# A change to a kernel

A Trainium2 kernel in raw Bass. Each change is traced through the code before it is run; then its result is given, and at the end why.

## The inputs

From the reference program:

~~~python
kernel_name = 'mk_adj_ffn_d1_adj_r2_e00a68'
~~~

The reference program's inputs, by name, type and shape:

~~~text
x: float32 [10000, 128]
adj: float32 [10000, 10000]
L0_gnn_item_feat: float32 [10000, 128]
L0_gnn_W_item: float32 [128, 128]
L0_gnn_b_item: float32 [128]
L0_gnn_W_user: float32 [128, 128]
L0_gnn_b_user: float32 [128]
L0_ffn_gate_w: float32 [128, 8]
L0_ffn_gate_b: float32 [8]
L0_ffn_w1: float32 [8, 128, 512]
L0_ffn_b1: float32 [8, 512]
L0_ffn_w2: float32 [8, 512, 128]
L0_ffn_b2: float32 [8, 128]
~~~

## The kernel

This version passes the check below. Parts that the changes do not touch are left out, as marked.

~~~python
import concourse.bass as bass
from concourse import mybir
from contextlib import ExitStack
P = 128
T = 10000
N = 10000
D = 128
E = 8
F = 512
FC = F // P
C = 1563
EPS = 1e-5
U = 500
NB = T // U
TP = 125
TJ = U // TP
KT = N // P
REST = N - KT * P
CT = 2
# ... lines 20 to 34 stand in the diff
STORE_LAG = 3
PROB, TOKEN, XN, W = 128, 129, 130, 258
NATS = 4
NOWHERE = 1 << 20
# ... lines 39 to 45 stand in the diff
    ALU, ACT, AX = mybir.AluOpType, mybir.ActivationFunctionType, mybir.AxisListType.X
    slots = nc.dram_tensor("slots", (EMPTY + TAIL, W), f32, kind="Internal").ap()
    x_v = x.rearrange("(u p j) d -> u p j d", p=TP, j=TJ)
    out_v = out.rearrange("(u p j) d -> u p j d", p=TP, j=TJ)
    y_all = nc.dram_tensor("y_all", (E, P, CP), f32, kind="Internal").ap()
    def rows_at(first, n):
        rows = slots[bass.ds(first, n * ROWS), :] if type(first) is not int else slots[first:first + n * ROWS, :]
        return rows.rearrange("(k p) w -> p k w", p=ROWS)
    def wait_alone(engine, semaphore, value):
        if type(value) is not int:
            engine.compute_val(value)
        engine.wait_ge(consts_in, 32)
        engine.wait_ge(semaphore, value)
    def stream(ctx, cst, wgt):
        def sb(name, shape, dt=f32):
            return ctx.enter_context(nc.sbuf_tensor(name, shape, dt))
        def pb(name, shape):
            return ctx.enter_context(nc.psum_tensor(name, shape, f32))
        def sem(name):
            return ctx.enter_context(nc.semaphore(name))
        h_hi = sb("h_hi", [P, (KT + 1) * D], f32r)
        h_lo = sb("h_lo", [P, (KT + 1) * D], f32r)
        raw = [sb(f"raw{i}", [P, CT * U]) for i in range(RAW)]
# ... lines 69 to 71 left out
        early = sb("early", [P, max(4 * CT * P, max(GROUPS) * W)])
        itm = [early[:, i * CT * P:(i + 1) * CT * P] for i in range(4)]
        fill = early[0:ROWS, 0:max(GROUPS) * W].rearrange("p (k w) -> p k w", w=W)
        b_part = [sb(f"b_part{i}", [PARTS, D], bf16) for i in range(PARTS)]
        b_left = [sb(f"b_left{i}", [PARTS, D]) for i in range(PARTS - 1)]
        b_sum = [sb(f"b_sum{i}", [PARTS, D]) for i in range(PARTS - 1)]
# ... lines 78 to 85 stand in the diff
        mv2 = sb("mv2", [TP, TJ, 2])
        std1 = sb("std1", [TP, TJ])
        std2 = sb("std2", [TP, TJ])
        rstd1 = sb("rstd1", [TP, TJ])
        rstd2 = sb("rstd2", [TP, TJ])
        xn1 = sb("xn1", [TP, TJ, D])
# ... lines 92 to 100 left out
        prob = sb("prob", [TP, TJ, E])
        cand = sb("cand", [TP, TJ, E])
        cmax = sb("cmax", [TP, TJ])
        onehot = sb("onehot", [TP, TJ, E])
        rowsum = sb("rowsum", [TP, E])
        carry = sb("carry", [TP, E])
        before = sb("before", [TP, TJ, E])
# ... lines 108 to 117 stand in the diff
        ps_r = pb("ps_r", [TP, TJ, D])
        ps_x1 = pb("ps_x1", [P, U])
        ps_x2 = pb("ps_x2", [P, U])
        ps_l = pb("ps_l", [TP, 64])
        ps_h = [pb(f"ps_h{i}", [P, CT * D]) for i in range(2)]
        zeroed, empty_set, fill_set = sem("zeroed"), sem("empty_set"), sem("fill_set")
        carried, tail_ready = sem("carried"), sem("tail_ready")
        raw_full = [sem(f"raw_full{i}") for i in range(RAW)]
        rest_full = sem("rest_full")
        itm_full = [sem(f"itm_full{i}") for i in range(4)]
        x_full = [sem(f"x_full{i}") for i in range(2)]
        hi_ready, lo_ready, chunk_done, user_added = sem("hi_ready"), sem("lo_ready"), sem("chunk_done"), sem("user_added")
# ... lines 130 to 152 stand in the diff
            return raw[c % RAW][:] if c < FULL else raw_rest[:]
        block = ctx.enter_context(nc.Block())
        @block.sync
        def _(sp):
            sp.dma_start(cst[:], const).then_inc(consts_in, 16)
            sp.dma_start(wgt[:], weights).then_inc(consts_in, 16)
# ... lines 159 to 162 left out
            def body(u, par):
                first = type(u) is int and u == 0
                if not (type(u) is int and u < 2):
                    sp.wait_ge(x1_ready, u - 1)
                sp.dma_start(xin[par][:], x_v[u]).then_inc(x_full[par], 16)
                for c in range(FULL):
                    if first:
                        load_item(c)
                    if not (first and c < RAW):
                        sp.wait_ge(lo_ready, u * CHUNKS + (c - RAW + 1))
                    row, at = c * CT // PER_ROW, c * CT % PER_ROW
                    sp.dma_start(raw[c % RAW][:], adj_main[u, row, :, at * U:(at + CT) * U]).then_inc(raw_full[c % RAW], 16)
                    if c == 10:
                        if first:
                            sp.wait_ge(zeroed, 1)
# ... lines 178 to 196 stand in the diff
                    sp.wait_ge(consts_in, 32)
                    tail = sp.value_load(tail_i[0:1, e:e + 1], min_val=0, max_val=EMPTY - TAIL)
                    sp.dma_start(rows_at(tail, max(GROUPS)), fill).then_inc(tails_set, 16)
# ... lines 200 to 210 stand in the diff
            def h_high(c):
                act.wait_ge(h_made, c + 1)
                rows, n, at = (P, CT * D, c * CT * D) if c < FULL else (REST, D, KT * D)
                nc.scalar.activation(h_hi[0:rows, at:at + n], ps_h[c % 2][0:rows, 0:n], ACT.Copy).then_inc(hhi_ready, 1)
            def split_high(u, c):
                if c < FULL:
                    loads = (FULL - c % RAW - 1) // RAW + 1
                    act.wait_ge(raw_full[c % RAW], (u * loads + (c // RAW + 1)) * 16)
                else:
                    act.wait_ge(rest_full, (u + 1) * 16)
                if not (type(u) is int and u == 0 and c < SPLIT):
                    act.wait_ge(chunk_done, u * CHUNKS + (c - SPLIT + 1))
                nc.scalar.activation(a_hi[c % SPLIT][:, 0:tiles(c) * U], source(c), ACT.Copy).then_inc(hi_ready, 1)
            def relu(v, par):
                act.wait_ge(chunk_done, (v + 1) * CHUNKS)
                if not (type(v) is int and v == 0):
                    act.wait_ge(relu_turned, v)
                nc.scalar.activation(rt[:], acc[par][:], ACT.Relu, bias=wgt[:, BUSER:BUSER + 1]).then_inc(relu_ready, 1)
# ... lines 229 to 231 left out
            def std_2(v):
                act.wait_ge(mv2_ready, v + 1)
                nc.scalar.activation(std2[:], mv2[:, :, 1], ACT.Sqrt, bias=eps[0:TP, :]).then_inc(std2_ready, 1)
            def copy_xn1t(u):
                act.wait_ge(xn1_turned, u + 1)
                if not (type(u) is int and u == 0):
                    act.wait_ge(user_added, u)
                nc.scalar.activation(xn1t[:], ps_x1[:], ACT.Copy).then_inc(xn1t_ready, 1)
            def copy_xn2t(v):
                act.wait_ge(xn2_turned, v + 1)
                if not (type(v) is int and v == 0):
                    act.wait_ge(logits_made, v)
                nc.scalar.activation(xn2t[:], ps_x2[:], ACT.Copy).then_inc(xn2t_ready, 1)
# ... lines 245 to 247 left out
            def body(u, par):
                first = type(u) is int and u == 0
                for c in range(CHUNKS):
                    split_high(u, c)
                    if first and c + 1 < CHUNKS:
                        h_high(c + 1)
                    if c == 3 and not first:
                        relu(u - 1, 1 - par)
                    if c == 13:
                        std_1(u)
                        if not first:
                            std_2(u - 1)
                    if c == 23:
                        copy_xn1t(u)
                    if c == 20 and not first:
                        copy_xn2t(u - 1)
                    if c == 26 and not first:
                        exp_(u - 1)
            act.wait_ge(consts_in, 32)
            act.wait_ge(set_up, 1)
            h_high(0)
            blocks(act, body)
            relu(NB - 1, 1)
            std_2(NB - 1)
            copy_xn2t(NB - 1)
            exp_(NB - 1)
        @block.vector
        def _(dve):
            def bias_parts():
                nc.vector.memset(ones_b[:], 1.0)
                left = wgt[0:PARTS, BITEM:BITEM + D]
                for i in range(PARTS):
                    nc.vector.tensor_copy(b_part[i][:], left).then_inc(b_step, 1)
                    dve.wait_ge(b_step, 2 * i + 1)
                    own = cst[0:PARTS, IDENT + i:IDENT + i + 1]
# ... lines 283 to 287 left out
                    elif i + 1 < PARTS:
                        nc.vector.scalar_tensor_tensor(out=b_sum[i][:], in0=b_part[i][:], scalar=own, in1=b_sum[i - 1][:],
                                                       op0=ALU.mult, op1=ALU.add).then_inc(b_step, 1)
                    if i + 1 < PARTS:
                        dve.wait_ge(b_step, 2 * i + 2)
                own = cst[0:PARTS, IDENT + PARTS - 1:IDENT + PARTS]
                for k in range(CT):
                    last = nc.vector.scalar_tensor_tensor(out=b_rows[:, k, :], in0=b_part[PARTS - 1][:], scalar=own,
                                                          in1=b_sum[PARTS - 2][:], op0=ALU.mult, op1=ALU.add)
                last.then_inc(b_ready, 1)
            nc.vector.memset(raw_rest[:], 0.0).then_inc(zeroed, 1)
            nc.vector.memset(eps[:], EPS)
            nc.vector.memset(carry[:], 0.0)
            nc.vector.memset(h_hi[:, KT * D:].bitcast(f32), 0.0)
            nc.vector.memset(h_lo[:, KT * D:].bitcast(f32), 0.0).then_inc(set_up, 1)
            dve.wait_ge(consts_in, 32)
            nc.vector.tensor_copy(tok[:], cst[0:TP, TOK0:TOK0 + TJ])
# ... lines 305 to 316 left out
            def stats_1(u, par):
                dve.wait_ge(x_full[par], (u + (2 - par)) * 8)
                for j in range(TJ):
                    last = nc.vector.bn_stats(st1[:, j, :], xin[par][:, j, :])
                last.then_inc(st1_ready, 1)
                wait_alone(dve, st1_ready, u + 1)
                for j in range(TJ):
                    last = nc.vector.bn_aggr(mv1[:, j, :], st1[:, j, :])
                last.then_inc(mv1_ready, 1)
            def norm_1(u, par):
                dve.wait_ge(std1_ready, u + 1)
                nc.vector.reciprocal(rstd1[:], std1[:]).then_inc(rstd1_ready, 1)
                dve.wait_ge(rstd1_ready, u + 1)
                if not (type(u) is int and u == 0):
                    dve.wait_ge(xn1_turned, u)
                for j in range(TJ):
                    last = nc.vector.tensor_scalar(xn1[:, j, :], xin[par][:, j, :], mv1[:, j, 0:1], rstd1[:, j:j + 1],
                                                   ALU.subtract, ALU.mult)
# ... lines 335 to 348 stand in the diff
                    last = nc.vector.bn_aggr(mv2[:, j, :], st2[:, j, :])
                last.then_inc(mv2_ready, 1)
            def norm_2(v):
                dve.wait_ge(std2_ready, v + 1)
                nc.vector.reciprocal(rstd2[:], std2[:]).then_inc(rstd2_ready, 1)
                dve.wait_ge(rstd2_ready, v + 1)
# ... lines 355 to 361 stand in the diff
                return a.unsqueeze(2).to_broadcast([TP, TJ, E])
            steps = [0]
            def step(v, instruction):
                steps[0] += 1
                instruction.then_inc(route, 1)
                dve.wait_ge(route, v * ROUTE_STEPS + steps[0])
            def gate_shift(v):
                steps[0] = 0
                dve.wait_ge(logits_made, v + 1)
                gateb = wgt[0:TP, GATEB:GATEB + TJ * E].rearrange("p (j e) -> p j e", e=E)
                step(v, nc.vector.tensor_tensor(logit[:], ps_l[:, 0:TJ * E].rearrange("p (j e) -> p j e", e=E), gateb, ALU.add))
                step(v, nc.vector.reduce_max(lmax[:], logit[:], AX))
                nc.vector.tensor_tensor(logit[:], logit[:], wide(lmax[:]), ALU.subtract).then_inc(shifted_ready, 1)
            def softmax(v):
                dve.wait_ge(exp_ready, v + 1)
# ... lines 377 to 385 stand in the diff
                step(v, nc.vector.tensor_tensor(onehot[:], cand[:], wide(cmax[:]), ALU.is_equal))
                nc.vector.reduce_sum(rowsum[:], onehot[:].rearrange("p j e -> p e j"), AX).then_inc(rowsum_ready, 1)
            def place(v):
                dve.wait_ge(counts_made, v + 1)
                step(v, nc.vector.tensor_tensor(before[:, 0, :], ps_l[:, 32:32 + E], carry[:], ALU.add))
                for j in range(1, TJ):
                    step(v, nc.vector.tensor_tensor(before[:, j, :], before[:, j - 1, :], onehot[:, j - 1, :], ALU.add))
            def address(v):
                last = nc.vector.tensor_tensor(carry[:], carry[:], ps_l[:, 40:40 + E], ALU.add)
                if type(v) is int and v == NB - 1:
                    last.then_inc(carried, 1)
                    dve.wait_ge(carried, 1)
                    nc.vector.scalar_tensor_tensor(out=tail_i[:], in0=carry[0:1, :], scalar=float(C), in1=cst[0:1, EOFF:EOFF + E],
                                                   op0=ALU.min, op1=ALU.add).then_inc(tail_ready, 1)
                nc.vector.tensor_scalar(over[:], before[:], float(C), float(NOWHERE), ALU.is_ge, ALU.mult)
# ... lines 401 to 415 stand in the diff
                    return cst[0:1, o:o + E * BLOCKS].rearrange("p (e b) -> p e b", e=E)
                nc.vector.tensor_tensor(unused[:], table(PSTART), carry[0:1, :].unsqueeze(2).to_broadcast([1, E, BLOCKS]),
                                        ALU.is_ge).then_inc(carried, 1)
                dve.wait_ge(carried, 2)
                nc.vector.scalar_tensor_tensor(out=page_i[:], in0=unused[:], scalar=float(EMPTY), in1=table(PBASE),
                                               op0=ALU.mult, op1=ALU.max).then_inc(pages_ready, 1)
            def body(u, par):
                first = type(u) is int and u == 0
                for c in range(CHUNKS):
                    split_low(u, c)
                    if first and c + 1 < CHUNKS:
                        h_low(c + 1)
                    if c == 2:
                        stats_1(u, par)
                    if c == 17:
                        norm_1(u, par)
                    if not first:
                        if c == 8:
                            add_x1(u - 1, 1 - par)
                        if c == 10:
# ... lines 436 to 442 stand in the diff
                        if c == 28:
# ... lines 444 to 454 stand in the diff
            add_x1(NB - 1, 1)
            stats_2(NB - 1)
            norm_2(NB - 1)
            gate_shift(NB - 1)
            softmax(NB - 1)
            choose(NB - 1)
            count_rows(NB - 1)
            place(NB - 1)
            address(NB - 1)
            slots_of(NB - 1)
            page_table()
        @block.tensor
        def _(pe):
            def make_h(c):
# ... lines 469 to 477 left out
                for k in range(n):
                    items = itm[c % 4][:, k * P:(k + 1) * P] if c < FULL else wgt[:, ITREST:ITREST + REST]
                    last = nc.tensor.matmul(ps_h[c % 2][0:rows, k * D:(k + 1) * D], items, wgt[:, WIT:WIT + D],
                                            start=False, stop=(k == n - 1))
                last.then_inc(h_made, 1)
            def products(u, par, c):
                if type(u) is int and u == 0:
                    pe.wait_ge(hlo_ready, c + 1)
                pe.wait_ge(lo_ready, u * CHUNKS + (c + 1))
                if c == 0 and not (type(u) is int and u < 2):
                    pe.wait_ge(relu_ready, u - 1)
                for k in range(tiles(c)):
# ... lines 490 to 492 left out
                    nc.tensor.matmul(acc[par][:], wh, hi, start=(t == 0), stop=False)
                    nc.tensor.matmul(acc[par][:], wh, lo, start=False, stop=False)
                    last = nc.tensor.matmul(acc[par][:], wl, hi, start=False, stop=(t == KT))
                last.then_inc(chunk_done, 1)
            def user_part(u, par):
                pe.wait_ge(xn1t_ready, u + 1)
                nc.tensor.matmul(acc[par][:], wgt[:, WUT:WUT + D], xn1t[:], start=False, stop=False).then_inc(user_added, 1)
            def turn_xn1(u):
                pe.wait_ge(xn1_ready, u + 1)
                for j in range(TJ):
                    last = nc.tensor.transpose(ps_x1[:, j * TP:(j + 1) * TP], xn1[:, j, :], ident[0:TP, 0:TP])
                last.then_inc(xn1_turned, 1)
            def turn_relu(v):
                pe.wait_ge(relu_ready, v + 1)
                for j in range(TJ):
                    last = nc.tensor.transpose(ps_r[:, j, :], rt[:, j * TP:(j + 1) * TP], ident)
                last.then_inc(relu_turned, 1)
# ... lines 510 to 516 stand in the diff
                for j in range(TJ):
                    last = nc.tensor.matmul(ps_l[:, j * E:(j + 1) * E], xn2t[:, j * TP:(j + 1) * TP], wgt[:, GATEW:GATEW + E],
                                            start=True, stop=True)
                last.then_inc(logits_made, 1)
            def count(v):
                pe.wait_ge(rowsum_ready, v + 1)
                nc.tensor.matmul(ps_l[:, 32:32 + E], cst[0:TP, TRI:TRI + TP], rowsum[:], start=True, stop=True)
                nc.tensor.matmul(ps_l[:, 40:40 + E], cst[0:TP, ONES:ONES + TP], rowsum[:], start=True, stop=True).then_inc(counts_made, 1)
            def body(u, par):
                first = type(u) is int and u == 0
                for c in range(CHUNKS):
                    if first and c + AHEAD < CHUNKS:
                        make_h(c + AHEAD)
                    products(u, par, c)
                    if c == 19:
                        turn_xn1(u)
                    if c == 26:
                        user_part(u, par)
                    if not first:
                        if c == 5:
                            turn_relu(u - 1)
                        if c == 17:
                            turn_xn2(u - 1)
                        if c == 21:
                            logits(u - 1)
                        if c == 30:
                            count(u - 1)
            pe.wait_ge(consts_in, 32)
            make_h(0)
            make_h(1)
            blocks(pe, body)
            turn_relu(NB - 1)
            turn_xn2(NB - 1)
            logits(NB - 1)
            count(NB - 1)
        @block.gpsimd
        def _(pool):
# ... lines 554 to 569 stand in the diff
        def pb(name, shape):
            return ctx.enter_context(nc.psum_tensor(name, shape, f32))
        def sem(name):
            return ctx.enter_context(nc.semaphore(name))
        GC = max(GROUPS) * ROWS
        w1r = [w1r_0, sb("w1r1", [P, F])]
# ... lines 576 to 580 left out
        nat = [sb(f"nat{i}", [ROWS, BLOCKS, W]) for i in range(NATS)]
# ... lines 582 to 584 left out
        hh = [sb(f"hh{i}", [P, FC, n * ROWS], f32r) for i, n in enumerate(GROUPS)]
        hl = [sb(f"hl{i}", [P, FC, n * ROWS], f32r) for i, n in enumerate(GROUPS)]
# ... lines 587 to 594 left out
        ps_o = [pb(f"ps_o{i}", [ROWS, 4, D]) for i in range(2)]
        w_full = [sem(f"w_full{i}") for i in range(2)]
        nat_full = [sem(f"nat_full{i}") for i in range(NATS)]
        nat_first = sem("nat_first")
        whi_ready, wlo_ready, x_turned = sem("whi_ready"), sem("wlo_ready"), sem("x_turned")
        xh_ready, xl_ready, up_made, relu_done = sem("xh_ready"), sem("xl_ready"), sem("up_made"), sem("relu_done")
        hh_ready, hl_ready, down_made, yt_ready = sem("hh_ready"), sem("hl_ready"), sem("down_made"), sem("yt_ready")
        y_turned, res_ready = sem("y_turned"), sem("res_ready")
        y_stored = [sem(f"y_stored{i}") for i in range(2)]
        flagging, bad_counted = sem("flagging"), sem("bad_counted")
        written = [sem(f"written{i}") for i in range(NATS)]
        ident = cst[:, IDENT:IDENT + P]
        def each(e, body):
            for n in range(E):
                body(n, n % 2)
        def at(n, least):
            return not (type(n) is int and n < least)
        def of(e, par):
# ... lines 613 to 615 left out
        def cols(g):
            return GFIRST[g] * ROWS, GROUPS[g] * ROWS
        def ahead(e, q, g, lead, do):
            if g + lead < G:
                do(e, q, g + lead)
            elif not (type(e) is int and e == E - 1):
                do(e + 1, 1 - q, g + lead - G)
        def behind(e, q, g, lag, do):
            if g >= lag:
                do(e, q, g - lag)
            elif not (type(e) is int and e == 0):
                do(e - 1, 1 - q, g - lag + G)
        def finish(e, q, g, do):
            if type(e) is int and e == E - 1 and g > 0:
# ... lines 630 to 636 left out
        block = ctx.enter_context(nc.Block())
        @block.sync
        def _(sp):
# ... lines 640 to 644 left out
            def load_x(e):
                for g in range(G):
                    first = e == 0 and g == 0
                    if at(e, NATS):
                        sp.wait_ge(written[e % NATS], (e // NATS) * (16 * BLOCKS))
                    sp.wait_ge(pages_ready, 1)
                    page = sp.value_load(page_i[0:1, e, GFIRST[g]:GFIRST[g] + 1], min_val=0, max_val=EMPTY)
                    sp.dma_start(nat[e % NATS][:, GFIRST[g]:GFIRST[g] + GROUPS[g], :],
                                 rows_at(page, GROUPS[g])).then_inc(nat_first if first else nat_full[e % NATS], 16)
# ... lines 654 to 657 left out
            def body(e, q):
                if not (type(e) is int and e == E - 1):
                    load_x(e + 1)
                    load_w(e + 1, 1 - q)
                for g in range(G):
                    behind(e, q, g, STORE_LAG, store_y)
# ... lines 664 to 671 left out
        def _(act):
# ... lines 673 to 710 left out
            def body(e, q):
                for g in range(G):
                    relu(e, q, g)
                    ahead(e, q, g, LEAD, x_high)
                    behind(e, q, g, DOWN_LAG, y_out)
                    if g == 1 and not (type(e) is int and e == E - 1):
                        w_high(e + 1, 1 - q)
# ... lines 718 to 724 left out
        def _(dve):
# ... lines 726 to 744 left out
            def result(e, q, g):
# ... lines 746 to 751 left out
                for k in range(GROUPS[g]):
                    row = nat[e % NATS][:, GFIRST[g] + k, :]
                    last = nc.vector.scalar_tensor_tensor(out=row[:, 0:D], in0=ps_o[b][:, k, :], scalar=row[:, PROB:PROB + 1],
                                                          in1=row[:, 0:D], op0=ALU.mult, op1=ALU.add)
                last.then_inc(res_ready, 1)
            def body(e, q):
                others = not (type(e) is int and e == E - 1)
                for g in range(G):
                    ahead(e, q, g, LEAD, x_low)
                    if g == 2 and others:
                        w_low(e + 1, 1 - q)
                    soon = type(e) is int and e == E - 1 and g > 1
                    if soon:
                        finish(e, q, g, result)
                    split_h(e, g)
                    if not soon:
                        finish(e, q, g, result)
# ... lines 769 to 771 left out
            each(dve, body)
# ... lines 773 to 779 left out
            nc.vector.reduce_sum(ybads[:], ybad[:], AX).then_inc(flagging, 1)
# ... lines 781 to 783 left out
        def _(pe):
            def turn_x(e, q, g):
# ... lines 786 to 790 left out
                for k in range(GROUPS[g]):
                    last = nc.tensor.transpose(ps_x[:, k * ROWS:(k + 1) * ROWS], nat[e % NATS][:, GFIRST[g] + k, XN:W],
                                               ident[0:ROWS, 0:ROWS])
                last.then_inc(x_turned, 1)
            def up(e, q, g):
# ... lines 796 to 799 left out
                for f in range(FC):
                    if not (type(e) is int and e == 0 and g == 0):
# ... lines 802 to 807 left out
            def down(e, q, g):
                _, n = cols(g)
                pe.wait_ge(hl_ready, e * G + (g + 1))
                if not (type(e) is int and e == 0 and g == 0):
                    pe.wait_ge(yt_ready, e * G + g)
                for f in range(FC):
# ... lines 814 to 817 left out
                    last = nc.tensor.matmul(o, w2l[q][:, f, :], hi, start=False, stop=(f == FC - 1))
                last.then_inc(down_made, 1)
            def turn_y(e, q, g):
                b = g % 2
                pe.wait_ge(yt_ready, e * G + (g + 1))
                if not (type(e) is int and e == 0 and g < 2):
                    pe.wait_ge(res_ready, e * G + (g - 1))
                for k in range(GROUPS[g]):
                    last = nc.tensor.transpose(ps_o[b][:, k, :], yt[b][:, k * ROWS:(k + 1) * ROWS], ident)
                last.then_inc(y_turned, 1)
            def body(e, q):
                for g in range(G):
                    up(e, q, g)
                    ahead(e, q, g, LEAD, turn_x)
                    behind(e, q, g, DOWN_LAG, down)
                    finish(e, q, g, turn_y)
            for g in range(LEAD):
                turn_x(0, 0, g)
            each(pe, body)
# ... lines 837 to 840 left out
            nc.tensor.matmul(ps_x[0:1, 0:1], ybads[:], cst[:, ONES:ONES + 1], start=True, stop=True).then_inc(bad_counted, 1)
        @block.gpsimd
        def _(pool):
            def write(e, q, g):
                wait_alone(pool, res_ready, e * G + (g + 1))
                for k in range(GROUPS[g]):
                    row = nat[e % NATS][:, GFIRST[g] + k, :]
                    token = row.bitcast(i32)[:, TOKEN:TOKEN + 1]
                    nc.gpsimd.indirect_dma_start(out, bass.IndirectOffsetOnAxis(ap=token, axis=0), row[:, 0:D], None,
                                                 bounds_check=T - 1, oob_is_err=False).then_inc(written[e % NATS], 16)
# ... lines 851 to 856 stand in the diff
            for i in range(NATS):
                pool.wait_ge(written[i], len(range(i, E, NATS)) * (16 * BLOCKS))
    def guard(ctx, cst):
        def sb(name, shape, dt=f32):
            return ctx.enter_context(nc.sbuf_tensor(name, shape, dt))
        yb = sb("yb", [P, ROWS])
        row = sb("row", [ROWS, W])
        y = sb("y", [ROWS, D])
        above = sb("above", [ROWS, D])
        below = sb("below", [ROWS, D])
        less = sb("less", [ROWS, D])
        finite = sb("finite", [ROWS, D], i32)
        fixed = sb("fixed", [ROWS, D])
        ps = ctx.enter_context(nc.psum_tensor("ps", [ROWS, D], f32))
        loaded, turned, guarding, rewritten, block_free = [
            ctx.enter_context(nc.semaphore(n)) for n in ("loaded", "turned", "guarding", "rewritten", "block_free")]
        STEPS = 5
        def every(engine, body):
            flag = engine.value_load(not_finite[0:1, 0:1])
            with engine.If(flag > 0):
                with engine.Fori(0, E) as e:
                    with engine.Fori(0, BLOCKS) as b:
                        body(e, b, e * BLOCKS + (b + 1))
        block = ctx.enter_context(nc.Block())
        @block.sync
        def _(sp):
            def body(e, b, k):
                sp.wait_ge(block_free, k)
                sp.dma_start(yb[:], y_all[e, :, bass.ds(b * ROWS, ROWS)]).then_inc(loaded, 16)
                page = sp.value_load(page_i[0:1, e, bass.ds(b, 1)], min_val=0, max_val=EMPTY)
                sp.dma_start(row[:], slots[bass.ds(page, ROWS), :]).then_inc(loaded, 16)
            every(sp, body)
        @block.tensor
        def _(pe):
            def body(e, b, k):
                pe.wait_ge(loaded, k * 32)
                nc.tensor.transpose(ps[:], yb[:], cst[:, IDENT:IDENT + P]).then_inc(turned, 1)
            every(pe, body)
        @block.vector
        def _(dve):
            def body(e, b, k):
                def step(i, instruction):
                    instruction.then_inc(guarding, 1)
                    wait_alone(dve, guarding, k * STEPS + (i - STEPS))
                wait_alone(dve, turned, k)
                step(1, nc.vector.tensor_scalar(y[:], ps[:], row[:, PROB:PROB + 1], None, ALU.mult))
                nc.vector.tensor_scalar(above[:], y[:], 0.0, 1e4, ALU.is_gt, ALU.mult)
                nc.vector.tensor_scalar(below[:], y[:], 0.0, 1e4, ALU.is_lt, ALU.mult)
                step(2, nc.vector.tensor_tensor(less[:], y[:], y[:], ALU.subtract))
                nc.vector.tensor_scalar(finite[:], less[:], 0.0, None, ALU.is_equal)
                step(3, nc.vector.tensor_tensor(fixed[:], above[:], below[:], ALU.subtract))
                step(4, nc.vector.copy_predicated(fixed[:], finite[:], y[:]))
                step(5, nc.vector.tensor_tensor(fixed[:], fixed[:], row[:, 0:D], ALU.add))
            every(dve, body)
        @block.gpsimd
        def _(pool):
            pool.sem_inc(block_free, 1)
            def body(e, b, k):
                wait_alone(pool, guarding, k * STEPS)
                nc.gpsimd.indirect_dma_start(out, bass.IndirectOffsetOnAxis(ap=row[:].bitcast(i32)[:, TOKEN:TOKEN + 1], axis=0),
                                             fixed[:], None, bounds_check=T - 1, oob_is_err=False).then_inc(rewritten, 16)
                wait_alone(pool, rewritten, k * 16)
                pool.sem_inc(block_free, 1)
            every(pool, body)
    with ExitStack() as ctx:
        not_finite = ctx.enter_context(nc.sbuf_tensor("not_finite", [1, 1], i32))
        consts_in = ctx.enter_context(nc.semaphore("consts_in"))
# ... lines 924 to 929 stand in the diff
        cst = ctx.enter_context(nc.sbuf_tensor("cst", [P, CONST_W], f32))
        wgt = ctx.enter_context(nc.sbuf_tensor("wgt", [P, WEIGHT_W], f32))
        with ExitStack() as inner:
            stream(inner, cst, wgt)
        with ExitStack() as inner:
            experts(inner, cst, wgt)
        with ExitStack() as inner:
            guard(inner, cst)
def kernel(x, adj, L0_gnn_item_feat, L0_gnn_W_item, L0_gnn_b_item, L0_gnn_W_user, L0_gnn_b_user,
# ... lines 939 to 943 left out
    a = np.asarray(adj).reshape(NB, TP, TJ, N)
    main = np.empty((NB, KT // PER_ROW, P, PER_ROW, TJ, TP), f)
    for u in range(NB):
        t = np.ascontiguousarray(a[u].transpose(2, 1, 0))
        main[u] = t[:KT * P].reshape(KT // PER_ROW, PER_ROW, P, TJ, TP).transpose(0, 2, 1, 3, 4)
    rest = np.ascontiguousarray(a[:, :, :, KT * P:].transpose(0, 3, 2, 1)).reshape(NB, REST, U)
    item_t = np.ascontiguousarray(np.asarray(L0_gnn_item_feat).T)
    const = np.zeros((P, CONST_W), f)
    const[:, IDENT:IDENT + P] = np.eye(P)
    const[:, TRI:TRI + P] = np.triu(np.ones((P, P)), 1)
    const[:, ONES:ONES + P] = 1.0
    const[:, REV:REV + TJ * E] = np.tile(np.arange(E, 0, -1), TJ)
    const[:, EOFF:EOFF + TJ * E] = np.tile(np.arange(E) * REGION, TJ)
    const[:, TOK0:TOK0 + TJ] = np.arange(P)[:, None] * TJ + np.arange(TJ)
    const[0, PBASE:PBASE + E * BLOCKS] = (np.arange(E)[:, None] * REGION + np.arange(BLOCKS) * ROWS).ravel()
    const[0, PSTART:PSTART + E * BLOCKS] = np.tile(np.repeat(np.array(GFIRST) * ROWS, GROUPS), E)
# ... lines 960 to 969 left out
    arrays = {
        "adj_main": main.reshape(NB, KT // PER_ROW, P, PER_ROW * U), "adj_rest": rest, "x_in": np.ascontiguousarray(x),
# ... lines 972 to 979 left out
~~~

## The check

Each version is built for the chip and then run in the instruction-level simulator with its race detector on. The run must end, and the outputs must be finite and agree with the reference within bounds. A version can fail by a data race, a semaphore race, a deadlock, NaN or inf, wrong values, a read of memory that it has not written, or a refusal by the build. The simulator fills memory that was never written with NaN and refuses most reads of bytes that still belong to an earlier tile.

## Change 1, to the kernel above

~~~diff
--- before.py
+++ after.py
@@ -20,15 +20,15 @@
 FULL = KT // CT
 CHUNKS = FULL + 1
 PER_ROW = 26
-RAW = 10
+RAW = 8
 SPLIT = 5
 PARTS = 3
 AHEAD = 2
-ROWS = 112
-BLOCKS = 14
+ROWS = 122
+BLOCKS = 13
 CP = ROWS * BLOCKS
-GROUPS = [4, 4, 3, 3]
-GFIRST = [0, 4, 8, 11]
+GROUPS = [4, 3, 3, 3]
+GFIRST = [0, 4, 7, 10]
 G = len(GROUPS)
 LEAD = 2
 DOWN_LAG = 2
@@ -39,7 +39,7 @@
 TAIL = max(GROUPS) * ROWS
 REGION = CP + TAIL
 EMPTY = E * REGION
-IDENT, TRI, ONES, REV, EOFF, TOK0, PBASE, PSTART, CONST_W = 0, 128, 256, 384, 416, 448, 452, 564, 676
+IDENT, TRI, ONES, REV, EOFF, TOK0, PBASE, PSTART, CONST_W = 0, 128, 256, 384, 416, 448, 452, 556, 660
 WIT, WUT, BITEM, ITREST, GATEW, GATEB, BUSER, B1, B2, WEIGHT_W = 0, 128, 256, 384, 400, 408, 440, 441, 473, 481
 def build(nc, adj_main, adj_rest, x, item_t, const, weights, w1, w2, out):
     f32, f32r, bf16, i32 = mybir.dt.float32, mybir.dt.float32r, mybir.dt.bfloat16, mybir.dt.int32
@@ -78,8 +78,6 @@
         b_rows = sb("b_rows", [PARTS, CT, D], bf16)
         ones_b = sb("ones_b", [PARTS, P], bf16)
         xin = [sb(f"xin{i}", [TP, TJ, D]) for i in range(2)]
-        pay = sb("pay", [TP, TJ, W])
-        pay_i = pay[:].bitcast(i32)
         st1 = sb("st1", [TP, TJ, 6])
         st2 = sb("st2", [TP, TJ, 6])
         mv1 = sb("mv1", [TP, TJ, 2])
@@ -108,10 +106,8 @@
         over = sb("over", [TP, TJ, E])
         where = sb("where", [TP, TJ, E])
         slot = sb("slot", [TP, TJ])
-        slot_i = sb("slot_i", [TP, TJ], i32)
+        slot_i = [sb(f"slot_i{i}", [TP, TJ], i32) for i in range(2)]
         tok = sb("tok", [TP, TJ])
-        most = sb("most", [TP, 1])
-        most_i = sb("most_i", [TP, 1], i32)
         tail_i = sb("tail_i", [1, E], i32)
         unused = sb("unused", [1, E, BLOCKS])
         acc = [pb(f"acc{i}", [P, U]) for i in range(2)]
@@ -130,23 +126,19 @@
         h_made, hhi_ready, hlo_ready = sem("h_made"), sem("hhi_ready"), sem("hlo_ready")
         st1_ready, mv1_ready, std1_ready, rstd1_ready = sem("st1_ready"), sem("mv1_ready"), sem("std1_ready"), sem("rstd1_ready")
         xn1_ready, xn1_turned, xn1t_ready = sem("xn1_ready"), sem("xn1_turned"), sem("xn1t_ready")
-        relu_ready, relu_turned, x1_ready, x1_stored = sem("relu_ready"), sem("relu_turned"), sem("x1_ready"), sem("x1_stored")
+        relu_ready, relu_turned, x1_ready = sem("relu_ready"), sem("relu_turned"), sem("x1_ready")
         st2_ready, mv2_ready, std2_ready, rstd2_ready = sem("st2_ready"), sem("mv2_ready"), sem("std2_ready"), sem("rstd2_ready")
         xn2_ready, xn2_turned, xn2t_ready, logits_made = sem("xn2_ready"), sem("xn2_turned"), sem("xn2t_ready"), sem("logits_made")
         route = sem("route")
         shifted_ready, exp_ready, rowsum_ready, counts_made = sem("shifted_ready"), sem("exp_ready"), sem("rowsum_ready"), sem("counts_made")
-        slots_ready, scattered = sem("slots_ready"), sem("scattered")
-        most_ready = sem("most_ready")
+        slots_ready, scattered = sem("slots_ready"), [sem(f"scattered{i}") for i in range(2)]
         placed, summed, set_up = sem("placed"), sem("summed"), sem("set_up")
         b_step, b_ready = sem("b_step"), sem("b_ready")
         ROUTE_STEPS = 16
         ident = cst[:, IDENT:IDENT + P]
         def blocks(e, body):
-            body(0, 0)
-            body(1, 1)
-            with e.Fori(1, NB // 2) as i:
-                body(i * 2, 0)
-                body(i * 2 + 1, 1)
+            for u in range(NB):
+                body(u, u % 2)
         def tiles(c):
             return CT if c < FULL else 1
         def source(c):
@@ -178,19 +170,14 @@
                         else:
                             sp.wait_ge(lo_ready, u * CHUNKS)
                         sp.dma_start(raw_rest[0:REST, :], adj_rest[u, :, :]).then_inc(rest_full, 16)
-                    if c == 6 and not (type(u) is int and u < 2):
-                        store_x1(u - 2)
+                    if c == 20 and u >= 1:
+                        store_x1(u - 1)
                     if type(u) is int and u == 1 and c == 12:
                         sp.wait_ge(fill_set, 2)
                         sp.dma_start(rows_at(EMPTY, max(GROUPS)), fill).then_inc(empty_set, 16)
             def store_x1(v):
-                wait_alone(sp, most_ready, v + 1)
-                sp.wait_ge(consts_in, 32)
-                most = sp.value_load(most_i[0:1, 0:1])
-                with sp.If(most > C):
-                    sp.dma_start(out_v[v], pay[:, :, 0:D]).then_inc(x1_stored, 16)
-                with sp.Else():
-                    sp.sem_inc(x1_stored, 16)
+                sp.wait_ge(x1_ready, v + 1)
+                sp.dma_start(out_v[v], pay[v % 2][:, :, 0:D]).then_inc(x1_stored[v % 2], 16)
             def fill_tails():
                 wait_alone(sp, tail_ready, 1)
                 for e in range(E):
@@ -200,11 +187,9 @@
             blocks(sp, body)
             sp.dma_start(w1r_0[:], w1[0]).then_inc(w_first, 16)
             sp.dma_start(w2r_0[:], w2[0].rearrange("(f p) d -> p f d", p=P)).then_inc(w_first, 16)
-            store_x1(NB - 2)
+            store_x1(NB - 1)
             fill_tails()
-            store_x1(NB - 1)
             sp.wait_ge(empty_set, 16)
-            sp.wait_ge(x1_stored, 16 * NB)
             sp.wait_ge(w_first, 32)
         @block.scalar
         def _(act):
@@ -335,14 +320,14 @@
                 last.then_inc(xn1_ready, 1)
             def add_x1(v, par):
                 dve.wait_ge(relu_turned, v + 1)
-                if not (type(v) is int and v == 0):
-                    dve.wait_ge(scattered, v * (16 * TJ))
-                    dve.wait_ge(x1_stored, v * 16)
-                nc.vector.tensor_tensor(pay[:, :, 0:D], ps_r[:], xin[par][:], ALU.add).then_inc(x1_ready, 1)
+                if v >= 2:
+                    dve.wait_ge(scattered[par], v // 2 * (16 * TJ))
+                    dve.wait_ge(x1_stored[par], v // 2 * 16)
+                nc.vector.tensor_tensor(pay[par][:, :, 0:D], ps_r[:], xin[par][:], ALU.add).then_inc(x1_ready, 1)
             def stats_2(v):
                 dve.wait_ge(x1_ready, v + 1)
                 for j in range(TJ):
-                    last = nc.vector.bn_stats(st2[:, j, :], pay[:, j, 0:D])
+                    last = nc.vector.bn_stats(st2[:, j, :], pay[v % 2][:, j, 0:D])
                 last.then_inc(st2_ready, 1)
                 wait_alone(dve, st2_ready, v + 1)
                 for j in range(TJ):
@@ -355,7 +340,7 @@
                 if not (type(v) is int and v == 0):
                     dve.wait_ge(xn2_turned, v)
                 for j in range(TJ):
-                    last = nc.vector.tensor_scalar(pay[:, j, XN:W], pay[:, j, 0:D], mv2[:, j, 0:1], rstd2[:, j:j + 1],
+                    last = nc.vector.tensor_scalar(pay[v % 2][:, j, XN:W], pay[v % 2][:, j, 0:D], mv2[:, j, 0:1], rstd2[:, j:j + 1],
                                                    ALU.subtract, ALU.mult)
                 last.then_inc(xn2_ready, 1)
             def wide(a):
@@ -377,9 +362,9 @@
                 step(v, nc.vector.reduce_sum(esum[:], ex[:], AX))
                 step(v, nc.vector.reciprocal(rsum[:], esum[:]))
                 step(v, nc.vector.tensor_tensor(prob[:], ex[:], wide(rsum[:]), ALU.mult))
-                step(v, nc.vector.reduce_max(pay[:, :, PROB], prob[:], AX))
+                step(v, nc.vector.reduce_max(pay[v % 2][:, :, PROB], prob[:], AX))
             def choose(v):
-                step(v, nc.vector.tensor_tensor(cand[:], prob[:], wide(pay[:, :, PROB]), ALU.is_equal))
+                step(v, nc.vector.tensor_tensor(cand[:], prob[:], wide(pay[v % 2][:, :, PROB]), ALU.is_equal))
                 step(v, nc.vector.tensor_tensor(cand[:], cand[:], cst[0:TP, REV:REV + TJ * E].rearrange("p (j e) -> p j e", e=E), ALU.mult))
                 step(v, nc.vector.reduce_max(cmax[:], cand[:], AX))
             def count_rows(v):
@@ -401,15 +386,13 @@
                 step(v, nc.vector.tensor_tensor(where[:], before[:], cst[0:TP, EOFF:EOFF + TJ * E].rearrange("p (j e) -> p j e", e=E), ALU.add))
                 step(v, nc.vector.tensor_tensor(where[:], where[:], over[:], ALU.add))
             def slots_of(v):
-                nc.vector.tensor_copy(pay_i[:, :, TOKEN], tok[:])
+                nc.vector.tensor_copy(pay[v % 2][:].bitcast(i32)[:, :, TOKEN], tok[:])
                 nc.vector.tensor_scalar(tok[:], tok[:], float(U), None, ALU.add)
                 nc.vector.tensor_tensor(where[:], where[:], onehot[:], ALU.mult).then_inc(placed, 1)
                 dve.wait_ge(placed, v + 1)
-                nc.vector.reduce_max(most[:], carry[:], AX)
                 nc.vector.reduce_sum(slot[:], where[:], AX).then_inc(summed, 1)
                 dve.wait_ge(summed, v + 1)
-                nc.vector.tensor_copy(slot_i[:], slot[:]).then_inc(slots_ready, 1)
-                nc.vector.tensor_copy(most_i[:], most[:]).then_inc(most_ready, 1)
+                nc.vector.tensor_copy(slot_i[v % 2][:], slot[:]).then_inc(slots_ready, 1)
                 assert steps[0] == ROUTE_STEPS, steps[0]
             def page_table():
                 def table(o):
@@ -436,7 +419,7 @@
                             stats_2(u - 1)
                         if c == 15:
                             norm_2(u - 1)
-                        if c == 24:
+                        if c == 25:
                             gate_shift(u - 1)
                         if c == 27:
                             softmax(u - 1)
@@ -444,11 +427,11 @@
                             choose(u - 1)
                         if c == 29:
                             count_rows(u - 1)
-                        if c == 32:
+                        if c == 35:
                             place(u - 1)
-                        if c == 33:
+                        if c == 36:
                             address(u - 1)
-                        if c == 34:
+                        if c == 37:
                             slots_of(u - 1)
             h_low(0)
             blocks(dve, body)
@@ -510,7 +493,7 @@
             def turn_xn2(v):
                 pe.wait_ge(xn2_ready, v + 1)
                 for j in range(TJ):
-                    last = nc.tensor.transpose(ps_x2[:, j * TP:(j + 1) * TP], pay[:, j, XN:W], ident[0:TP, 0:TP])
+                    last = nc.tensor.transpose(ps_x2[:, j * TP:(j + 1) * TP], pay[v % 2][:, j, XN:W], ident[0:TP, 0:TP])
                 last.then_inc(xn2_turned, 1)
             def logits(v):
                 pe.wait_ge(xn2t_ready, v + 1)
@@ -554,16 +537,17 @@
             def scatter(v):
                 wait_alone(pool, slots_ready, v + 1)
                 for j in range(TJ):
-                    nc.gpsimd.indirect_dma_start(slots, bass.IndirectOffsetOnAxis(ap=slot_i[:, j:j + 1], axis=0),
-                                                 pay[:, j, :], None, bounds_check=EMPTY - 1,
-                                                 oob_is_err=False).then_inc(scattered, 16)
+                    nc.gpsimd.indirect_dma_start(slots, bass.IndirectOffsetOnAxis(ap=slot_i[v % 2][:, j:j + 1], axis=0),
+                                                 pay[v % 2][:, j, :], None, bounds_check=EMPTY - 1,
+                                                 oob_is_err=False).then_inc(scattered[v % 2], 16)
             pool.wait_ge(h_made, CHUNKS)
             nc.gpsimd.memset(fill, 0.0).then_inc(fill_set, 1)
             pool.wait_ge(fill_set, 1)
             nc.gpsimd.memset(fill[:, :, TOKEN].bitcast(i32), NOWHERE).then_inc(fill_set, 1)
-            with pool.Fori(0, NB) as v:
+            for v in range(NB):
                 scatter(v)
-            pool.wait_ge(scattered, 16 * TJ * NB)
+            for i in range(2):
+                pool.wait_ge(scattered[i], 16 * TJ * NB // 2)
     def experts(ctx, cst, wgt):
         def sb(name, shape, dt=f32):
             return ctx.enter_context(nc.sbuf_tensor(name, shape, dt))
@@ -851,6 +835,8 @@
             def body(e, q):
                 for g in range(G):
                     finish(e, q, g, write)
+            for i in range(2):
+                pool.wait_ge(x1_stored[i], 16 * NB // 2)
             each(pool, body)
             for g in range(G - DOWN_LAG, G):
                 write(E - 1, 1, g)
@@ -924,6 +910,8 @@
         w1r_0 = ctx.enter_context(nc.sbuf_tensor("w1r0", [P, F], f32))
         w2r_0 = ctx.enter_context(nc.sbuf_tensor("w2r0", [P, FC, D], f32))
         w_first = ctx.enter_context(nc.semaphore("w_first"))
+        pay = [ctx.enter_context(nc.sbuf_tensor(f"pay{i}", [TP, TJ, W], f32)) for i in range(2)]
+        x1_stored = [ctx.enter_context(nc.semaphore(f"x1_stored{i}")) for i in range(2)]
         page_i = ctx.enter_context(nc.sbuf_tensor("page_i", [1, E, BLOCKS], i32))
         pages_ready = ctx.enter_context(nc.semaphore("pages_ready"))
         tails_set = ctx.enter_context(nc.semaphore("tails_set"))
~~~

### Trace

1. Hunks in order.
 - Constants: RAW 10→8; ROWS 122, BLOCKS 13, GROUPS [4,3,3,3], GFIRST [0,4,7,10].
 - Columns of `const`: PSTART 556, CONST_W 660.
 - `pay` leaves `stream` and becomes two outer tiles; `slot_i` becomes two; `most`, `most_i`, `most_ready` go.
 - `x1_stored` becomes two outer semaphores, `scattered` two inner ones.
 - `blocks` and the Pool loop are unrolled in Python.
 - SP: `store_x1(u-1)` at c==20, unconditional; final `x1_stored` wait removed.
 - Vector: `add_x1` waits by parity; stats, norm, route and slots use `pay[v%2]`; gate_shift 24→25, place/address/slots_of 32/33/34→35/36/37.
 - PE: turn_xn2 reads `pay[v%2]`. Pool: scatter uses both parities; `experts` gains two `x1_stored` waits.

2. Geometry. CP = 122*13 = 1586, at least C = 1563. TAIL = 488, REGION = 2074, EMPTY = 16592. GROUPS sums to 13 and GFIRST is its running sum. PBASE 452+104 = 556, PSTART 556+104 = 660, so the table slices fit CONST_W exactly.

3. Does the tail fill cover every unused row that is loaded, without hitting the next expert? A used group has its start below the count, and its length is at most 488, so the unused rows end within 488 of the count. With the count capped at 1563 the fill ends at 2051, below 2074. The largest tail is 7*2074+1563 = 16081, below the `max_val` 16592-488 = 16104. An unused page goes to EMPTY, and EMPTY+488 is the row count of `slots`. Closed by the arithmetic.

4. Shapes. `ps_x` slices reach 4*122 = 488 fp32 columns, 1952 B, inside a 2 KiB bank. `ps_o` is [122,4,128], exactly 2048 B. `fill` needs 4*258 = 1032 columns and `early` is max(1024,1032). Partitions 122 ≤ 128. The per-slot `written` waits use 16*BLOCKS, and the groups give 13 DMAs per expert, so 208 each.

5. RAW = 8, FULL = 39, CHUNKS = 40. In `split_high`, `loads` is 5 for slots 0..6 (38//8+1, 32//8+1) and 31//8+1 = 4 for slot 7; the chunks 7,15,23,31 are four. Reuse: unit u, c=0 waits for lo_ready u*40-7; the previous slot-0 chunk is 32 of u-1, done at (u-1)*40+33 = u*40-7. c=7 waits for u*40, and its predecessor 31 needs u*40-8. c=8 waits for u*40+1. All are covered. The body of split_low is left out.

6. `pay[par]` reuse. `add_x1(v)` is the first writer of a unit. v=0,1: never-used buffers. v=2: `scattered[0]` ≥ 1*64 and `x1_stored[0]` ≥ 16, meaning scatter(0) and store(0). v=3: the same on parity 1. v=19: 9*64 = 576 and 144, counting units 1..17 on parity 1. Can a later unit's increments meet the wait? scatter(v) waits for slots_ready v+1, which follows add_x1(v) on Vector, so scatter(v) cannot add to its own parity before the wait. store_x1(v) waits for x1_ready v+1, likewise. No mixing. Each full count therefore means the data has landed.

7. The other writers of `pay[v%2]`: XN by norm_2, PROB by softmax, TOKEN by slots_of. All follow add_x1(v) in the Vector queue, hence after the scatter of v-2. norm_2 also waits for xn2_turned v, covering PE's read of v-2. All four fields are written before slots_ready v+1: 0:D, PROB, TOKEN (its bitcast is on the same tile) and XN. `slot_i[v%2]` was read by scatter(v-2), finished before add_x1(v).

8. Is the store racing the later writes? store reads 0:D while XN, PROB and TOKEN are written in other columns; the next write to 0:D is behind `x1_stored[par]`. Disjoint bytes.

9. Two scatters, v and v+1, may now be in flight together on `slots`. Do they overlap? Each token gets a distinct position through `carry` plus `before`; overflow rows gain NOWHERE and fall to the bounds check. Rows differ, as among the four DMAs of a single scatter.

10. `out` is now written always by store_x1, then by the experts' indirect DMAs. An issue order would not do, since the Trainium skill's DMA page orders DMAs only through a full completion semaphore. Pool waits for `x1_stored[i]` ≥ 160 before `each(pool, body)`; parity 0 and 1 each receive ten stores of 16. The removed SP wait is thus replaced. The last store may outlive `stream`, but `pay` and the semaphores are outer, so its source is not reused. The guard's writes are on Pool after that wait.

11. Removed waits: most_ready on SP. xin reload for unit u waits for x1_ready u-1, meaning add_x1(u-2), the last reader. The tail fill still waits for tail_ready. `carry` is read for `page_table` behind `carried`.

12. Deadlock? SP c==20 of u waits for x1_ready u, from Vector c==8. Vector needs raw chunk 8 only, already issued. That add_x1 needs relu_turned from PE c==5 and ACT c==3, and stores and scatters two units older, issued in unit u-2 or early u-1. Scatter(v) is issued after slots_of at c==37 of v+1, while its wait is at c==8 of v+3. The final Pool waits are 640 each: ten units of 64.

13. Moved route. gate_shift at 25 needs logits from PE 21, from ACT 20, PE 17, Vector 15. Exp on ACT 26 needs Vector 25; softmax at 27 needs ACT 26, whose split waits for PE chunk 21. count on PE 30 needs rowsum from Vector 29; place at 35 follows. Step total 2+4+3+1+4+2 = 16, as asserted. `ps_l` is next written by logits(v+1), behind norm_2(v+1), after address(v) on Vector.

14. Unrolled arguments are ints: `v >= 2` and `v // 2` are plain. x_full is (u+2-par)*8: 16, 16, 32, ..., 160 for u=19. `wait_alone` skips compute_val for ints.

15. Space. `stream` loses two raw tiles (8000 B) and gains one more pay (4128 B). `experts` carries 8256 B of pay, with nat 4128 B smaller (4*258*4) and hh/hl together 4*4*18*2 = 576 B larger; several tiles are left out, so the total cannot be formed. The listed large tiles (nat 53664, hh/hl 50752, pay 8256) leave much of 208 KiB.

16. No fault follows from the printed lines. The riskiest new access is the unconditional `out` store beside the expert writes, closed by `pool.wait_ge(x1_stored[i], 16 * NB // 2)`; next is the double `pay`, closed by the parity waits of `add_x1`. The remaining doubt is expert SBUF space in left-out lines. The forecast is a pass.

Verdict before the run: it passes the check (chance of passing: 87 in 100).

### Result

The version passed the check. It also gave the right result on a Trainium2 chip.

## Why change 1 passed

A near version failed with a data race:

~~~text
RaceCondition: Single-core race (core 0)
WRITE(slot_i) without proper synchronization with prior op READ(slot_i) that updates scattered0 to 16, but this WRITE only waited on scattered0 >= 0.
Prior Instruction I-14694 :  PL DMACopy out=[dt.float32@slots_set:[[258, 17080], [1, 258]]] in=[dt.float32@pay0_set:[[1032, 125], [1, 258]], dt.int32@slot_i_set:[[4, 125], [1, 1]], R[Pool_val_16591_14692]] queue=qPoolDynamic mode=Copy oob_is_err=False cce_op=AluOpType.bypass single_packet=False ant_dge_precooked=False  update:S[scattered0]+=16
[cut]
~~~

From that version to this one (the hunks that bear on the fault; 3 others are left out):

~~~diff
--- before.py
+++ after.py
@@ -107,8 +107,6 @@
         where = sb("where", [TP, TJ, E])
         slot = sb("slot", [TP, TJ])
-        slot_i = sb("slot_i", [TP, TJ], i32)
+        slot_i = [sb(f"slot_i{i}", [TP, TJ], i32) for i in range(2)]
         tok = sb("tok", [TP, TJ])
-        most = sb("most", [TP, 1])
-        most_i = sb("most_i", [TP, 1], i32)
         tail_i = sb("tail_i", [1, E], i32)
         unused = sb("unused", [1, E, BLOCKS])
@@ -400,9 +391,7 @@
                 nc.vector.tensor_tensor(where[:], where[:], onehot[:], ALU.mult).then_inc(placed, 1)
                 dve.wait_ge(placed, v + 1)
-                nc.vector.reduce_max(most[:], carry[:], AX)
                 nc.vector.reduce_sum(slot[:], where[:], AX).then_inc(summed, 1)
                 dve.wait_ge(summed, v + 1)
-                nc.vector.tensor_copy(slot_i[:], slot[:]).then_inc(slots_ready, 1)
-                nc.vector.tensor_copy(most_i[:], most[:]).then_inc(most_ready, 1)
+                nc.vector.tensor_copy(slot_i[v % 2][:], slot[:]).then_inc(slots_ready, 1)
                 assert steps[0] == ROUTE_STEPS, steps[0]
             def page_table():
@@ -549,5 +538,5 @@
                 wait_alone(pool, slots_ready, v + 1)
                 for j in range(TJ):
-                    nc.gpsimd.indirect_dma_start(slots, bass.IndirectOffsetOnAxis(ap=slot_i[:, j:j + 1], axis=0),
+                    nc.gpsimd.indirect_dma_start(slots, bass.IndirectOffsetOnAxis(ap=slot_i[v % 2][:, j:j + 1], axis=0),
                                                  pay[v % 2][:, j, :], None, bounds_check=EMPTY - 1,
                                                  oob_is_err=False).then_inc(scattered[v % 2], 16)
~~~

The easiest break is the slot-index buffer. Vector writes it in `slots_of(v)`; the Pool queue's indirect DMAs read it asynchronously. The only wait of Vector on those DMAs is in `add_x1`: `if v >= 2: dve.wait_ge(scattered[par], v // 2 * (16 * TJ))`, which reaches back to scatter(v-2), not scatter(v-1).

The near version had this parity wait and double `pay`, but one `slot_i`. Its message names a DMA of scatter on `pay0` reading `slot_i` and raising `scattered0` to 16, the first such increment, so scatter(0). The write had waited only for `scattered0 >= 0`; it is likely `slots_of(1)`, since `add_x1(0)` and `add_x1(1)` skip the wait.

Here `slot_i[v % 2]` gives that write another buffer. The first reuse of `slot_i[0]` is `slots_of(2)`, after `add_x1(2)` on Vector waited for 64, all four DMAs of scatter(0). The original kernel kept one buffer safe with `dve.wait_ge(scattered, v * (16 * TJ))`, reaching back to scatter(v-1).

The rule, from the code and the message: a buffer that is read by an asynchronous DMA and rewritten by a compute engine in every unit needs as many copies as the completion wait ahead of the rewrite lags in units. The Trainium skill's DMA page adds that only the full completion count shows that a DMA has landed.

The trace in hindsight. The forecast was right. Steps 6 and 7 decided it: the parity counts (64 at v=2, 576 at v=19), and that `slot_i[v%2]` was read by scatter(v-2), finished before `add_x1(v)`. Step 16 ranks the `out` store and double `pay` as riskiest and does not name `slot_i`, though step 7 had closed it. Step 4 rests on the left-out shape of `ps_x`, step 5 on the unseen `split_low`, and step 15 on left-out tiles; the passing run settles that the build fits, and that the simulator met no race, deadlock or wrong values. The correct chip run agrees.

To carry over. When a completion wait is relaxed from the previous unit to the one two back by splitting its semaphore by parity, check that every buffer those DMAs read, the index operand as well as the payload, is also split by parity.
